# A change to a kernel

A Trainium2 kernel in raw Bass. Each change is traced through the code before it is run; then its result is given, and at the end why.

## The inputs

From the reference program:

~~~python
kernel_name = 'mk_xattn_ffn_d2_seqx_r8_52d185'
~~~

The reference program's inputs, by name, type and shape:

~~~text
x: float32 [4, 256, 256]
ctx_512: float32 [4, 256, 64]
mask_SxS2_bk1: bool [256, 256]
mask_BxS2_bf0: bool [4, 256]
L0_xattn_Wq: float32 [2048, 256]
L0_xattn_w_kc_q: float32 [16, 128, 192]
L0_xattn_w_kc_kv: float32 [16, 128, 64]
L0_xattn_W_qr: float32 [16, 192, 64]
L0_xattn_W_kr: float32 [16, 64, 64]
L0_xattn_Wo: float32 [256, 2048]
L0_ffn_w_fc: float32 [1024, 256]
L0_ffn_w_proj: float32 [256, 1024]
L1_xattn_Wq: float32 [64, 64]
L1_xattn_bq: float32 [64]
L1_xattn_Wk: float32 [64, 64]
L1_xattn_bk: float32 [64]
L1_ffn_w_router: float32 [256]
L1_ffn_b_router: float32 []
L1_ffn_norm1_w: float32 [256]
L1_ffn_wv: float32 [256, 256]
L1_ffn_bv: float32 [256]
L1_ffn_wo: float32 [256, 256]
L1_ffn_norm2_w: float32 [256]
L1_ffn_w_gate: float32 [256, 704]
L1_ffn_w_up: float32 [256, 704]
L1_ffn_w_down: float32 [704, 256]
~~~

## The kernel

This version passes the check below. Parts that the changes do not touch are left out, as marked.

~~~python
from contextlib import ExitStack
import concourse.bass as bass
from concourse import mybir
ALU = mybir.AluOpType
ACT = mybir.ActivationFunctionType
AX = mybir.AxisListType.X
F32 = mybir.dt.float32
F32R = mybir.dt.float32r
BF16 = mybir.dt.bfloat16
U16 = mybir.dt.uint16
U8 = mybir.dt.uint8
ABSMAX = bass.bass_isa.ReduceOp.absmax
P = 128
B, S, D = 4, 256, 256
TOK = B * S
NT = TOK // P
DK = D // P
H, K, DC, DCQ, R = 16, 128, 64, 192, 64
PAIRS = H // 2
RT = 2 * DCQ // P
CH = 512
FF0 = 4 * D
FT0 = FF0 // P
FF1 = 704
FT1 = -(-FF1 // P)
HK1 = 64
FP8_MAX = 448.0
MASKED = -1.5e38
NUNIT = 2 * B
SLOTS = 12
OUT_BANK = (0, 7, 2, 1)
AHEAD = 4
PREPS = 4
# ... lines 34 to 41 stand in the diff
GROUPS = 2 * PAIRS
STEP = SLOTS // 2
UNIT_AT = {0: 0, 1: 1, 3: 2, 4: 3}
TURN_AFTER = 3
CONTEXT_AT = 17
LAST = STEP * (GROUPS - 1) + CONTEXT_AT + 3
LAST_PAIR = SLOTS * PAIRS
PREP_AT = (1, 5, 7, 11)
SCALE_AT = LAST_PAIR - SLOTS + 3
CAST_AT = LAST_PAIR - 1
def unit_at(s):
    n, k = s // STEP - 2, UNIT_AT.get(s % STEP)
    return 4 * n + k if k is not None and 0 <= n < GROUPS else None
def batch_at(s):
    n, late = divmod(s - CONTEXT_AT, STEP // 2)
    return n if late == 0 and 0 <= n < B * PAIRS else None
def last_pair_at(s):
    n, late = divmod(s - LAST_PAIR - 7, STEP // 2)
    return n if late == 0 and 0 <= n < B else None
HALF = DCQ // 2
Q_BANK = (0, 1, 3, 4, 5, 6)
PIECE = 512
W8_PIECES = 2 * DK * FF0 // PIECE
C_WQ = 0
C_KCQ = C_WQ + 2 * D
C_KCKV = C_KCQ + 2 * DCQ
C_WO = C_KCKV + 2 * DC
C_QR = C_WO + 2 * D
C_KR = C_QR + 2 * DCQ
# ... lines 71 to 81 left out
def build(nc, x, ctx_t, ctx_n, blob, const_a, const_b, wq1_t, wk1_t, attn_mask, key_mask,
          w_fc_t, w_proj_t, small, w_router, wv_t, wo, w_gate, w_up, w_down, out):
    with ExitStack() as ctx:
        def sb(name, shape, dt=F32):
            return ctx.enter_context(nc.sbuf_tensor(name, shape, dt))
        def sem(name):
            return ctx.enter_context(nc.semaphore(name))
# ... lines 89 to 151 left out
        wgu_high = sb("wgu_high", [P, DK, 2 * FF1], F32R)
        wgu_rest = sb("wgu_rest", [P, DK, 2 * FF1], F32R)
        tail_all = sb("tail_all", [P, 2 * 2 * RT * CH])
        qk1 = sb("qk1", [P, NT, S])
        mbias = sb("mbias", [P, NT, S])
        wd = sb("wd", [P, FT1, D])
        wr = sb("wr", [P, D])
        with ExitStack() as attention_only:
# ... lines 160 to 166 left out
            mA = early("mA", [P, 2, S], U8)
            mK = early("mK", [P, B, S], U8)
            wqk1 = early("wqk1", [HK1, 2, HK1])
        weights_only.close()
        wd_high = sb("wd_high", [P, FT1, D], F32R)
        wd_rest = sb("wd_rest", [P, FT1, D], F32R)
        gated_hi = sb("gated_hi", [P, FT1, CH], F32R)
        gated_lo = sb("gated_lo", [P, FT1, CH], F32R)
# ... lines 175 to 190 left out
        wg = blobs[:, 0:DK * FF1].rearrange("p (a b) -> p a b", a=DK)
        wu = blobs[:, DK * FF1:2 * DK * FF1].rearrange("p (a b) -> p a b", a=DK)
# ... lines 193 to 195 left out
        bank = [ctx.enter_context(nc.psum_tensor(f"bank{i}", [P, 512], F32)) for i in range(8)]
# ... lines 197 to 200 left out
        d_x, d_ca, d_cb, d_ctx, d_small, d_mask = (sem(n) for n in
                                                    ("d_x", "d_ca", "d_cb", "d_ctx", "d_small", "d_mask"))
# ... lines 203 to 211 left out
        norm_ready, gate_done = sem("norm_ready"), sem("gate_done")
        turned = sem("turned")
        turned_copied = sem("turned_copied")
        qk_ready, qk_copied = sem("qk_ready"), sem("qk_copied")
        kv_turned, kv_ready, kva_ready = (sem(n) for n in ("kv_turned", "kv_ready", "kva_ready"))
        prep_ready, w1_high, w1_parts = sem("prep_ready"), sem("w1_high"), sem("w1_parts")
        wqk_ready = sem("wqk_ready")
        wkvo_ready = sem("wkvo_ready")
        turned_high = sem("turned_high")
        rot_ready, joined = sem("rot_ready"), sem("joined")
        ctx1_here, q_ready = sem("ctx1_here"), sem("q_ready")
        u_ready, u_copied = sem("u_ready"), sem("u_copied")
        scores_ready, max_ready, probs_ready = sem("scores_ready"), sem("max_ready"), sem("probs_ready")
        probsT_ready, probsT_copied = sem("probsT_ready"), sem("probsT_copied")
        sum_turned, normed, pv_ready, cT_copied = sem("sum_turned"), sem("normed"), sem("pv_ready"), sem("cT_copied")
        attn_ready, x1_ready = sem("attn_ready"), sem("x1_ready")
        wmax_ready, wmax_turned, wdiag_ready = sem("wmax_ready"), sem("wmax_turned"), sem("wdiag_ready")
        wmax_here, wscale_ready, wcast_ready, w8_ready = (sem(n) for n in
                                                         ("wmax_here", "wscale_ready", "wcast_ready", "w8_ready"))
        pad_ready, turned_max, cast_ready = sem("pad_ready"), sem("turned_max"), sem("cast_ready")
        everywhere = sem("everywhere")
        inv_ready, v_ready, x8_ready = sem("inv_ready"), sem("v_ready"), sem("x8_ready")
        m_ready = sem("m_ready")
        x8T_ready, x8T_copied = sem("x8T_ready"), sem("x8T_copied")
        z_ready, z_copied = sem("z_ready"), sem("z_copied")
        hscale_ready = sem("hscale_ready")
        square_ready, h8_ready = sem("square_ready"), sem("h8_ready")
        z2_ready, step_ready = sem("z2_ready"), sem("step_ready")
        mlp_ready, x2_ready = sem("mlp_ready"), sem("x2_ready")
# ... lines 241 to 247 stand in the diff
        h2_ready = sem("h2_ready")
        gate_ready, silu_ready, act_ready = sem("gate_ready"), sem("silu_ready"), sem("act_ready")
        down_ready, y_ready, base_ready = sem("down_ready"), sem("y_ready"), sem("base_ready")
        base_added, shifted_ready = sem("base_added"), sem("shifted_ready")
        v_first, shift3_ready = sem("v_first"), sem("shift3_ready")
        gated_high, gated_low = sem("gated_high"), sem("gated_low")
        wd_rounded, wd_low, down_taken = sem("wd_rounded"), sem("wd_low"), sem("down_taken")
        ident = ca[:, A_ID:A_ID + P]
        cosq = cb[:, B_CQ:B_CQ + RT * S].rearrange("p (r s) -> p r s", r=RT)
        sinq = cb[:, B_SQ:B_SQ + RT * S].rearrange("p (r s) -> p r s", r=RT)
        def w_view(f, start, n, parts=2):
            return wb[f % NBLOB][:, start:start + parts * n].rearrange("p (h n) -> p h n", h=parts)
        def w1_parts_of(w, i, folded):
            heads = folded[:, 0:2 * DCQ].rearrange("p (h u n) -> p h u n", h=2, u=2)
            shared = w[:, i, 2 * P:3 * P].rearrange("p (u h n) -> p h u n", u=2, h=2)
            return ((w[:, i, 0:2 * P].rearrange("p (h u n) -> p h u n", h=2, u=2), heads[:, :, :, 0:DC]),
                    (shared, heads[:, :, :, DC:HALF]))
        def w8_piece(j):
            half, lo = j // (W8_PIECES // 2), j % (W8_PIECES // 2) * PIECE
            dst = (wfc8, wpr8)[half][:].rearrange("p a b -> p (a b)")
            return half, (wst, wst2)[half][:, lo:lo + PIECE], dst[:, lo:lo + PIECE], \
                bf_m[:].rearrange("p a t -> p (a t)")[:, j % 4 * PIECE:(j % 4 + 1) * PIECE]
        def q_bank(m):
            return bank[Q_BANK[m]] if m < QSTEPS else pq
        def rots(n):
            return rot_low[n % 2][:], rot_up[:], rot_z[n % 2][:]
        def hbuf(t):
            return h_rows[:, t, :]
        def atbuf(t):
            return at_rows[:, t, :]
        def res_bank(t):
            return bank[t]
        def vo_bank(i):
            return (bank[1][:, 0:D], bank[3][:, 0:D], bank[1][:, D:2 * D])[i]
        def silu(n):
            return tails[0][:, n % 2, 0, :]
        def gatedT(ft):
            return [tails[0][:, 0, 1, :], tails[0][:, 0, 2, :], tails[0][:, 1, 1, :], tails[0][:, 1, 2, :],
                    tails[1][:, 0, 0, :], tails[1][:, 0, 1, :]][ft][0:rows_of(ft), :]
        def rows_of(ft):
            return min(P, FF1 - ft * P)
        def gate_bank(n):
            return bank[2 * GATE_PAIR[n]]
        def up_bank(n):
            return bank[2 * GATE_PAIR[n] + (n % FT1 < FT1 - 1)]
        def down_bank(t):
            return bank[DOWN_BANK[t]]
# ... lines 295 to 301 stand in the diff
            x_v = x.rearrange("(t p) d -> p t d", p=P)
            sp.dma_start(xs[:, 0:4, :], x_v[:, 0:4, :]).then_inc(d_x, 16)
            sp.dma_start(xs[:, 4:8, :], x_v[:, 4:8, :]).then_inc(d_x2, 16)
            sp.dma_start(ident, const_a[:, 0:A_CN]).then_inc(d_id, 16)
            sp.dma_start(wb[0][:, 0:C_KCKV], blob[0][:, 0:C_KCKV]).then_inc(d_first, 16)
            sp.dma_start(cb[:], const_b).then_inc(d_cb, 16)
            sp.dma_start(wb[0][:, C_KCKV:BLOB], blob[0][:, C_KCKV:BLOB]).then_inc(d_blob[0], 16)
            sp.dma_start(ca[:, A_CN:CA], const_a[:, A_CN:CA]).then_inc(d_ca, 16)
            sp.dma_start(ctxn, ctx_n.rearrange("(t p) d -> p t d", p=P)).then_inc(d_ctx, 16)
            sp.dma_start(wb[1], blob[1]).then_inc(d_blob[1], 16)
            sp.dma_start(sm[:], small).then_inc(d_small, 16)
            sp.wait_ge(turned, 4)
            sp.dma_start(wst.rearrange("p (k f) -> p k f", k=DK),
                         w_fc_t.rearrange("(k p) f -> p k f", p=P)).then_inc(d_fc, 16)
            sp.wait_ge(kv_ready, 1)
            sp.dma_start(wst2.rearrange("p (k f) -> p k f", k=FT0),
                         w_proj_t.rearrange("(k p) f -> p k f", p=P)).then_inc(d_pr, 16)
            for f in range(NBLOB, PAIRS):
                sp.wait_ge(prep_ready, PREPS * (f - NBLOB + 1))
                sp.dma_start(wb[f % NBLOB], blob[f]).then_inc(d_blob[f % NBLOB], 16)
            sp.wait_ge(prep_ready, PREPS * PAIRS)
            sp.dma_start(wg, w_gate.rearrange("(k p) f -> p k f", p=P)).then_inc(d_gate, 16)
            sp.dma_start(wu, w_up.rearrange("(k p) f -> p k f", p=P)).then_inc(d_gate, 16)
            sp.wait_ge(scores_ready, NUNIT * PAIRS)
            sp.dma_start(ctx1[:], ctx_t).then_inc(ctx1_here, 16)
            sp.dma_start(wqk1[:, 0, :], wq1_t).then_inc(d_wqk1, 16)
            sp.dma_start(wqk1[:, 1, :], wk1_t).then_inc(d_wqk1, 16)
            sp.dma_start(mA[:], attn_mask.rearrange("(a p) s -> p a s", p=P)).then_inc(d_mask, 16)
            sp.dma_start(mK[:].rearrange("p b s -> p (b s)"),
                         key_mask.rearrange("(o b) s -> o (b s)", o=1).to_broadcast([P, TOK])).then_inc(d_mask, 16)
# ... lines 332 to 334 left out
            full = FF1 // P
            sp.dma_start(wd[:, 0:full, :],
                         w_down[0:full * P, :].rearrange("(k p) f -> p k f", p=P)).then_inc(d_ffn1, 16)
            sp.dma_start(wd[0:FF1 - full * P, full, :], w_down[full * P:FF1, :]).then_inc(d_ffn1, 16)
# ... lines 339 to 344 left out
        def _(pool):
            steps = [0]
            def in_order(ins):
                steps[0] += 1
                ins.then_inc(pool_step, 1)
                pool.wait_ge(pool_step, steps[0])
# ... lines 351 to 373 left out
            kt = bf_m[:].rearrange("p a t -> p (a t)").bitcast(F32)[:, 0:NT * DC].rearrange("p (b a d) -> p b a d", b=B, a=2)
            cx = ctxn.rearrange("p (b a) d -> p b a d", b=B)
            kv_rows = kva[:]
            ka = kv_rows.rearrange("p (b a) d -> p b a d", b=B)
# ... lines 378 to 380 left out
            for a in range(2):
                pool.tensor_tensor(ka[:, :, a, :], cx[:, :, a, :], cosn[:, a, :].unsqueeze(1).to_broadcast([P, B, DC]),
                                   ALU.mult)
                for lo, other in ((0, hd), (hd, 0)):
                    ins = pool.tensor_tensor(kt[:, :, a, lo:lo + hd], cx[:, :, a, other:other + hd],
                                             sinn[:, a, lo:lo + hd].unsqueeze(1).to_broadcast([P, B, hd]), ALU.mult)
            in_order(ins)
            pool.tensor_tensor(kv_rows, kv_rows, kt.rearrange("p b a d -> p (b a) d"), ALU.add).then_inc(kva_ready, 1)
            join(0, 0)
            join(0, 1)
            join(0, 2)
            join(1, 0)
            join(1, 1)
            join(1, 2)
            for s in range(SLOTS, LAST + 1):
                m = s // 2
                if unit_at(s - 1) is not None:
                    norm_probs(unit_at(s - 1))
                if s % 2 == 1 and m < ALLQ:
                    join(m // RT, m % RT)
            pool.wait_ge(d_small, 16)
            pool.wait_ge(rot_ready, ALLQ)
            for k in range(DK):
                in_order(pool.memset(bvb[:, k, :], 1.0))
                ins = pool.tensor_scalar(bvb[:, k, :], bvb[:, k, :], sm[:, M_BV + k:M_BV + k + 1], None, ALU.mult)
            ins.then_inc(bvb_ready, 1)
            pool.wait_ge(d_mask, 32)
            in_order(pool.tensor_scalar(ktmp[:].rearrange("p (b s) -> p b s", b=B), mK[:], MASKED, None,
                                        ALU.mult))
# ... lines 410 to 428 stand in the diff
                    .then_inc(wgu_low, 1)
            def powers(n, gr, a, o):
                lo, hi = gr * NT // 2, (gr + 1) * NT // 2
                power(n, a[:, lo:hi], minus_half[:, lo:hi], o[:, lo:hi])
            def shifted_tiles(gr):
                pool.wait_ge(vo_copied, 3)
                pool.wait_ge(square_ready, NT)
                for t in range(gr * NT // 2, (gr + 1) * NT // 2):
                    pool.wait_ge(norm_ready, NT + t + 1)
                    pool.tensor_tensor(atbuf(t), xn[:, t, :], bvo, ALU.add).then_inc(shifted_ready, 1)
            powers(4, 0, c_ve, c_y)
            powers(5, 0, c_ve, c_y)
            powers(6, 0, c_q, c_y1)
            shifted_tiles(0)
            powers(7, 0, c_ve, c_y)
            powers(8, 1, c_ve, c_y)
            powers(9, 1, c_ve, c_y)
            powers(10, 1, c_q, c_y1)
            shifted_tiles(1)
            powers(11, 1, c_ve, c_y)
            pool.wait_ge(norm_ready, 2 * NT)
            pool.wait_ge(h2_ready, NT)
            for gr in range(2):
                lo, hi = gr * NT // 2, (gr + 1) * NT // 2
                pool.tensor_tensor(qk1[:, lo:hi, :], xs[:, lo:hi, :], xn[:, lo:hi, :], ALU.add).then_inc(base_ready, 1)
        @block.scalar
        def _(act):
            def turned_copy(first, dst, done, parts):
                for n, i in enumerate(parts):
# ... lines 458 to 474 left out
            for t in range(4, NT):
                act.activation(xn[:, t, :], xs[:, t, :], ACT.Identity, bias=negmean[:, t:t + 1],
                               scale=rstd[:, t:t + 1]).then_inc(norm_ready, 1)
# ... lines 478 to 493 left out
            for s in range(SLOTS, LAST + 1):
# ... lines 495 to 519 left out
                if slot - 1 in (PREP_AT[0], PREP_AT[2]) and f + 1 < PAIRS:
                    fold_copy(f + 1, PREP_AT.index(slot - 1))
                n = batch_at(s)
                if n is not None:
                    g, b = n // B, n % B
                    act.wait_ge(pv_ready, n + 1)
                    act.copy(cT[:, g, b * S:(b + 1) * S], pV[b % 2][:, 0:S]).then_inc(cT_copied, 1)
                if 0 <= s - CAST_AT < W8_PIECES:
                    j = s - CAST_AT
                    half, src, _, step = w8_piece(j)
                    act.wait_ge(wscale_ready, 1)
                    if j >= 4:
                        act.wait_ge(w8_ready, j - 3)
                    act.activation(step, src, ACT.Abs, scale=wsi20[:, half:half + 1])
                    act.activation(src, src, ACT.Copy, scale=wsi[:, half:half + 1]).then_inc(wcast_ready, 1)
            def step_size(t):
                if t:
                    act.wait_ge(v_ready, t)
                else:
                    act.wait_ge(v_first, 1)
                act.activation(steps_x[:, t, :], xn[:, t, :], ACT.Abs, scale=2.0 ** 20).then_inc(m_ready, 1)
            def round_gate(i):
                act.wait_ge(d_gate, 32)
                w, cols = wgu_parts[i]
                act.copy(wgu_high[:, :, cols], w).then_inc(wgu_rounded, 1)
            def qk_copy(b):
                act.wait_ge(qk_ready, 4 + b + 1)
                act.activation(qk1[:, 2 * b:2 * b + 2, :].rearrange("p a s -> p (a s)"), bank[QK_BANK[b]][:], ACT.Copy,
                               scale=float(HK1) ** -0.5).then_inc(qk_copied, 1)
            def x8T_copies(c):
                act.wait_ge(x8T_ready, c + 1)
                for k in range(DK):
                    act.copy(x8T[:, k, c * CH:(c + 1) * CH],
                             bank[4 + 2 * c + k][:].bitcast(BF16)[:, 0:CH]).then_inc(x8T_copied, 1)
            def z_square(n):
                c, ft = n // FT0, n % FT0
# ... lines 556 to 561 stand in the diff
                    n = 2 * i + c
                    act.wait_ge(qk_ready, n + 1)
                    act.activation(proj1[:, i, c * CH:(c + 1) * CH], bank[4 + n][0:HK1, :], ACT.Identity,
                                   bias=sm[0:HK1, M_BQ + i:M_BQ + i + 1]).then_inc(qk_copied, 1)
            for k in range(DK):
                act.wait_ge(vo_ready, k + 1)
                act.activation(wvo[:, k, :], vo_bank(k), ACT.Copy,
                               scale=sm[:, M_N1 + k:M_N1 + k + 1]).then_inc(vo_copied, 1)
            act.wait_ge(vo_ready, 3)
            act.copy(bvo, vo_bank(2)).then_inc(vo_copied, 1)
            step_size(0)
            step_size(1)
            step_size(2)
            step_size(3)
            step_size(4)
            step_size(5)
            round_gate(0)
            round_gate(1)
            x8T_copies(0)
            step_size(6)
            step_size(7)
            round_gate(2)
            round_gate(3)
            x8T_copies(1)
            for n in range(2 * FT0):
                z_square(n)
            act.wait_ge(hscale_ready, 1)
            act.wait_ge(w8_ready, W8_PIECES)
            act.wait_ge(mbias_ready, 1)
            act.wait_ge(z2_ready, 2 * FT0)
            for t in range(NT):
# ... lines 593 to 599 left out
                ins = act.activation(m, r, ACT.Copy, scale=sc[:, 1:2])
# ... lines 601 to 604 left out
                act.activation(v, r, ACT.Copy, scale=sc[:, 0:1]).then_inc(square_ready, 1)
# ... lines 606 to 614 left out
            for p, k in wd_parts:
                act.copy(wd_high[p, k, :], wd[p, k, :]).then_inc(wd_rounded, 1)
            softmax(0)
            def norm_rows(c):
                act.wait_ge(shift3_ready, c + 1)
                for t in range(4 * c, 4 * c + 4):
                    act.activation(xn[:, t, :], xs[:, t, :], ACT.Identity, bias=negmean[:, t:t + 1],
                                   scale=rstd[:, t:t + 1]).then_inc(norm_ready, 1)
            def tail_copy(c):
                for k in range(DK):
                    act.wait_ge(turned, 6 + 4 * c + k + 1)
                    act.activation(tail_hi[:, k, :], bank[4 + 2 * c + k][:], ACT.Copy,
                                   scale=sm[:, M_N2 + k:M_N2 + k + 1]).then_inc(tail_high, 1)
            norm_rows(0)
            turned_copy(4, tailT, turned_copied, (0, 1))
            def h_squares(c):
                for t in range(4 * c, 4 * c + 4):
                    act.wait_ge(h_ready, t + 1)
                    act.activation(mbias[:, t, :], hbuf(t), ACT.Square, accum_out=ssq[:, t:t + 1]).then_inc(ssq_ready, 1)
# ... lines 634 to 636 left out
            def silus(n):
                m = rows_of(n % FT1)
                act.wait_ge(gate_ready, n + 1)
                if n >= 2:
                    act.wait_ge(act_ready, n - 1)
                act.activation(silu(n)[P - m:P, :], gate_bank(n)[0:m, :], ACT.Silu).then_inc(silu_ready, 1)
            def high_part(n):
                c, ft = n // FT1, n % FT1
                act.wait_ge(act_ready, n + 1)
                if c:
                    act.wait_ge(down_ready, 4)
                act.copy(gated_hi[0:rows_of(ft), ft, :], gatedT(ft)).then_inc(gated_high, 1)
# ... lines 649 to 677 left out
        def _(dve):
            steps = [0]
            def in_order(ins):
                steps[0] += 1
                ins.then_inc(dve_step, 1)
                dve.wait_ge(dve_step, steps[0])
# ... lines 684 to 696 left out
            def normalise(t):
                return dve.tensor_scalar(xn[:, t, :], xs[:, t, :], mv[:, t, 0:1], rstd[:, t:t + 1],
                                         ALU.subtract, ALU.mult)
            def w1_low(f, i):
                dve.wait_ge(w1_high, 2 * f + i + 1)
                for (to, src), (high, _) in zip(w1_parts_of(w1[f % 2][1], i, fold_bank(f, i)),
                                                w1_parts_of(w1[f % 2][0], i, fold_bank(f, i))):
                    ins = dve.tensor_tensor(to, src, high.bitcast(F32), ALU.subtract)
                ins.then_inc(w1_parts, 1)
            def turned_low(i):
                dst = (i % 2, slice((i // 2) * CH, (i // 2 + 1) * CH))
                dve.wait_ge(turned_high, i + 1)
                dve.tensor_tensor(xnT[1][:, dst[0], dst[1]], bank[4 + i][:], xnT[0][:, dst[0], dst[1]].bitcast(F32),
                                  ALU.subtract).then_inc(turned_copied, 1)
# ... lines 711 to 770 left out
            for s in range(SLOTS, LAST + 1):
# ... lines 772 to 807 left out
                if 0 <= s - CAST_AT - 1 < W8_PIECES:
# ... lines 809 to 811 left out
                    in_order(dve.scalar_tensor_tensor(out=src, in0=step, scalar=1.5 * 2.0 ** 14, in1=src,
                                                      op0=ALU.max, op1=ALU.subtract))
                    dve.scalar_tensor_tensor(out=dst, in0=step, scalar=1.5 * 2.0 ** 14, in1=src,
                                             op0=ALU.max, op1=ALU.subtract).then_inc(w8_ready, 1)
# ... lines 816 to 818 left out
            in_order(x1_tiles(B - 2))
            for t in range(NT - 2):
                dve.bn_aggr(mv[:, t, :], stats[:, t, :])
            dve.wait_ge(attn_ready, B)
            dve.tensor_tensor(xs[:, NT - 2:NT, :].rearrange("p t d -> p (t d)"), bank[OUT_BANK[B - 1]][:],
                              xs[:, NT - 2:NT, :].rearrange("p t d -> p (t d)"), ALU.add).then_inc(x1_ready, 1)
            dve.wait_ge(x1_ready, B)
# ... lines 826 to 837 left out
            dve.tensor_tensor(spread[:, 0, :], spread[:, 0, :], mean, ALU.subtract)
            in_order(dve.tensor_tensor(spread[:, 1, :], mean, spread[:, 1, :], ALU.subtract))
# ... lines 840 to 856 left out
            for t in range(NT):
                dve.wait_ge(m_ready, t + 1)
                in_order(dve.scalar_tensor_tensor(out=xn[:, t, :], in0=steps_x[:, t, :], scalar=1.5 * 2.0 ** 14,
                                                  in1=xn[:, t, :], op0=ALU.max, op1=ALU.subtract))
                dve.scalar_tensor_tensor(out=x8[:, t, :], in0=steps_x[:, t, :], scalar=1.5 * 2.0 ** 14, in1=xn[:, t, :],
                                         op0=ALU.max, op1=ALU.subtract).then_inc(x8_ready, 1)
            for n in range(2 * FT0):
                c, ft = n // FT0, n % FT0
                dve.wait_ge(z_ready, n + 1)
                dve.tensor_scalar(relu[:, ft, c * CH:(c + 1) * CH], bank[n % 4][:], 0.0, 0.0, ALU.max, ALU.max,
# ... lines 867 to 895 left out
            def gate_scores(gr):
                for t in range(*groups[gr]):
                    dve.scalar_tensor_tensor(out=xn[:, t, :], in0=xs[:, t, :], scalar=mv[:, t, 0:1], in1=qk1[:, t, :],
                                             op0=ALU.subtract, op1=ALU.mult).then_inc(gate_done, 1)
            def mask_scores(gr):
# ... lines 901 to 903 left out
                for t in range(lo, hi):
                    ins = dve.scalar_tensor_tensor(out=xn[:, t, :], in0=xn[:, t, :], scalar=rstd[:, t:t + 1],
                                                   in1=mbias[:, t, :], op0=ALU.mult, op1=ALU.add)
# ... lines 907 to 915 left out
                    dve.scalar_tensor_tensor(out=xs[:, t, :], in0=xn[:, t, :], scalar=c_r[:, t:t + 1],
                                             in1=xs[:, t, :], op0=ALU.mult, op1=ALU.add).then_inc(x3_ready, 1)
            def x3_statistics(gr):
                lo, hi = groups[gr]
                for t in range(lo, hi):
                    dve.wait_ge(x3_ready, t + 1)
                    ins = dve.bn_stats(stats[:, t, :], xs[:, t, :])
                in_order(ins)
                aggregate(5 + 4 * gr, lo, hi)
                in_order(dve.reciprocal(c_q[:, lo:hi], c_ve[:, lo:hi]))
                in_order(dve.tensor_tensor(c_q[:, lo:hi], c_q[:, lo:hi], mv[:, lo:hi, 1], ALU.mult))
                dve.tensor_scalar(c_q[:, lo:hi], c_q[:, lo:hi], 1e-6, None, ALU.add).then_inc(variance_ready, 1)
            def norm_tiles(gr):
                lo, hi = groups[gr]
                newton(5 + 4 * gr, rstd, lo, hi)
                for t in range(lo, hi):
                    normalise(t).then_inc(norm_ready, 1)
            def h_tile(t):
                dve.wait_ge(res_ready, t + 1)
                dve.wait_ge(shifted_ready, t + 1)
                dve.scalar_tensor_tensor(out=hbuf(t), in0=res_bank(t)[:, 0:D], scalar=r1[:, t:t + 1],
                                         in1=atbuf(t), op0=ALU.mult, op1=ALU.add).then_inc(h_ready, 1)
            def h_square(gr):
                lo, hi = groups[gr]
                dve.wait_ge(ssq_ready, hi)
                dve.tensor_scalar(c_ve[:, lo:hi], ssq[:, lo:hi], 1.0 / D, 1e-6, ALU.mult,
                                  ALU.add).then_inc(variance_ready, 1)
            def h2_tiles(gr):
                lo, hi = groups[gr]
# ... lines 945 to 950 stand in the diff
                                         op0=ALU.max, op1=ALU.subtract).then_inc(step_ready, 1)
            def h8_second(t):
                dve.wait_ge(step_ready, t + 1)
                dve.scalar_tensor_tensor(out=h8[:, :, t * P:(t + 1) * P],
                                         in0=hm[t % 3].rearrange("p (f s) -> p f s", f=FT0), scalar=1.5 * 2.0 ** 14,
                                         in1=hv[t % 3].rearrange("p (f s) -> p f s", f=FT0),
                                         op0=ALU.max, op1=ALU.subtract).then_inc(h8_ready, 1)
            def h8_tile(t):
                h8_first(t)
                h8_second(t)
            dve.wait_ge(z2_ready, 2 * FT0)
            dve.wait_ge(mbias_ready, 1)
            in_order(dve.tensor_scalar(hv[0].rearrange("p (f s) -> p f s", f=FT0), relu[:, :, 0:P], sc[:, 0:1], None,
                                       ALU.mult))
            for t in range(3):
                h8_tile(t)
            x2_tile(0)
            h8_tile(3)
            x2_tile(1)
            h8_tile(4)
            x2_tile(2)
            in_order(x2_tile(3))
            aggregate(4, 0, half)
            dve.wait_ge(mbias_ready, 1)
            dve.wait_ge(qk_copied, 6)
            gate_scores(0)
            mask_scores(0)
            largest(0)
            h8_tile(5)
            x3_sums(0)
            x3_statistics(0)
            x2_tile(4)
            newton(5, rstd, 0, half)
            dve.scalar_tensor_tensor(out=negmean[:, 0:half], in0=mv[:, 0:half, 0], scalar=-1.0, in1=rstd[:, 0:half],
                                     op0=ALU.mult, op1=ALU.mult).then_inc(shift3_ready, 1)
            h8_tile(6)
            x2_tile(5)
            dve.wait_ge(variance_ready, 6)
            newton(6, r1, 0, half, of=(c_q, c_y1))
            h_tile(0)
            h8_first(7)
            for t in range(1, half):
                h_tile(t)
# ... lines 994 to 999 stand in the diff
            def tail_lows(c):
                for k in range(DK):
                    dve.wait_ge(tail_high, 2 * c + k + 1)
                    dve.scalar_tensor_tensor(out=tail_lo[:, k, :], in0=bank[4 + 2 * c + k][:],
                                             scalar=sm[:, M_N2 + k:M_N2 + k + 1], in1=tail_hi[:, k, :].bitcast(F32),
                                             op0=ALU.mult, op1=ALU.subtract).then_inc(tail_low, 1)
            in_order(x2_tile(7))
            aggregate(8, half, NT)
            tail_lows(0)
            dve.wait_ge(qk_copied, 8)
# ... lines 1010 to 1019 stand in the diff
                m = rows_of(ft)
                dve.wait_ge(silu_ready, n + 1)
                dve.tensor_tensor(gatedT(ft), up_bank(n)[P - m:P, :], silu(n)[P - m:P, :],
                                  ALU.mult).then_inc(act_ready, 1)
            def low_part(n):
                c, ft = n // FT1, n % FT1
                m = rows_of(ft)
                dve.wait_ge(gated_high, n + 1)
                dve.tensor_tensor(gated_lo[0:m, ft, :], gatedT(ft), gated_hi[0:m, ft, :].bitcast(F32),
                                  ALU.subtract).then_inc(gated_low, 1)
            def add_base(t):
                dve.tensor_tensor(hbuf(t), hbuf(t), xs[:, t, :], ALU.add).then_inc(base_added, 1)
            def routes():
                dve.wait_ge(d_router, 16)
                for t in range(NT):
                    ins = dve.scalar_tensor_tensor(out=wst2[:, t * D:(t + 1) * D], in0=xn[:, t, :], scalar=1.0,
                                                   in1=wr[:], op0=ALU.mult, op1=ALU.mult,
                                                   accum_out=score[:, t:t + 1])
                in_order(ins)
                in_order(dve.tensor_scalar(routed[:], score[:], sm[:, M_BR:M_BR + 1], 0.0, ALU.add, ALU.is_gt))
            def take(t):
                dve.wait_ge(down_ready, t + 1)
                dve.wait_ge(base_added, t + 1)
                dve.tensor_tensor(hbuf(t), down_bank(t)[:, 0:D], hbuf(t), ALU.add).then_inc(down_taken, 1)
            def choose(t):
                dve.wait_ge(down_taken, t + 1)
                dve.wait_ge(base_ready, t // half + 1)
                dve.copy_predicated(qk1[:, t, :], routed[:, t:t + 1].to_broadcast([P, D]), hbuf(t))\
                    .then_inc(y_ready, 1)
            gated(0)
            x3_statistics(1)
            gated(1)
            newton(9, rstd, half, NT)
            dve.scalar_tensor_tensor(out=negmean[:, half:NT], in0=mv[:, half:NT, 0], scalar=-1.0, in1=rstd[:, half:NT],
                                     op0=ALU.mult, op1=ALU.mult).then_inc(shift3_ready, 1)
            dve.wait_ge(variance_ready, 10)
            newton(10, r1, half, NT, of=(c_q, c_y1))
            gated(2)
            gated(3)
            low_part(0)
            low_part(1)
# ... lines 1061 to 1066 stand in the diff
            h_square(1)
            low_part(4)
            low_part(5)
            dve.wait_ge(variance_ready, 11)
            newton(11, r2, half, NT)
            h2_tiles(1)
            for t in range(half):
                add_base(t)
            tail_lows(1)
            for t in range(half):
                take(t)
            routes()
            gated(6)
            choose(0)
            choose(1)
            gated(7)
            low_part(6)
            choose(2)
            choose(3)
            gated(8)
            low_part(7)
            for t in range(half, NT):
                add_base(t)
            gated(9)
            low_part(8)
            gated(10)
            low_part(9)
            low_part(10)
            gated(11)
# ... lines 1096 to 1100 left out
        def _(pe):
# ... lines 1102 to 1207 left out
            def context(n):
                b = n % B
# ... lines 1210 to 1220 left out
            def project_ahead(n):
                t, f = n // (PAIRS - 1), n % (PAIRS - 1)
                if f == 0:
                    pe.wait_ge(cT_copied, B * (PAIRS - 1) + t // 2 + 1 - B)
# ... lines 1225 to 1234 left out
            def project_last(i):
                pe.wait_ge(cT_copied, B * (PAIRS - 1) + i + 1)
# ... lines 1237 to 1261 left out
            for s in range(SLOTS, LAST + 1):
# ... lines 1263 to 1273 left out
                if slot in PREP_AT and f + 1 < PAIRS:
                    prep(f + 1, PREP_AT.index(slot))
# ... lines 1276 to 1298 left out
            project_last(B - 1)
            pe.wait_ge(x1_ready, B)
# ... lines 1301 to 1323 left out
            def expand(n):
                c, ft = n // FT0, n % FT0
                if ft == 0:
# ... lines 1327 to 1329 left out
                for k in range(DK):
                    ins = pe.matmul(bank[n % 4][:], wfc8[:, k, ft * P:(ft + 1) * P],
# ... lines 1332 to 1349 left out
            pe.wait_ge(bvb_ready, 1)
# ... lines 1351 to 1373 left out
            for b in range(1, B):
# ... lines 1375 to 1377 left out
            def contract(t):
                pe.wait_ge(h8_ready, t + 1)
                if t >= 2:
                    pe.wait_ge(x2_ready, t - 1)
                for ft in range(FT0):
                    ins = pe.matmul(bank[6 + t % 2][:, 0:D], h8[:, ft, t * P:(t + 1) * P], wpr8[:, ft, :],
                                    start=(ft == 0), stop=(ft == FT0 - 1))
                ins.then_inc(mlp_ready, 1)
            def turn_norm(c):
                turn(1, lambda t: xn[:, t, :], norm_ready, NT, (2 * c, 2 * c + 1))
            def attend(c):
                pe.wait_ge(turned_copied, 6 + 2 * c)
                for t in range(4 * c, 4 * c + 4):
                    for k in range(DK):
                        ins = pe.matmul(res_bank(t)[:, 0:D], tailT[:, k, t * P:(t + 1) * P], wvo[:, k, :],
                                        start=(k == 0), stop=(k == DK - 1))
                    ins.then_inc(res_ready, 1)
            contract(0)
            for t in range(1, 5):
                keep_busy(6, 3)
                contract(t)
            keep_busy(28, 3)
            contract(5)
            keep_busy(24, 3)
            pe.wait_ge(qk_copied, 8)
            turn_norm(0)
            contract(6)
            attend(0)
            contract(7)
# ... lines 1407 to 1430 stand in the diff
                ins.then_inc(gate_ready, 1)
            def down(t, fts):
# ... lines 1433 to 1438 stand in the diff
                return ins
            def down_two(t):
                down(t, range(FT1 - 1))
                down(t + 1, range(FT1 - 1))
# ... lines 1443 to 1463 stand in the diff
def tables(np):
    def sincos(dim):
        expo = np.arange(0, dim, 2, dtype=np.float32) / np.float32(dim)
        inv = (1 / (10000.0 ** expo.astype(np.float64)).astype(np.float32)).astype(np.float32)
        f = np.repeat(np.arange(S, dtype=np.float32)[:, None] * inv[None, :], 2, axis=1).astype(np.float64)
        return np.sin(f).astype(np.float32), np.cos(f).astype(np.float32)
    sin_q, cos_q = sincos(DCQ)
    own, rest = np.arange(DC), np.tile(np.arange(DC, HALF), 2)
    cos_t, sin_t = cos_q.T, sin_q.T
    cos_rows = [np.concatenate([cos_t[i], cos_t[i + HALF]]) for i in (own, own, rest)]
    sin_rows = [np.concatenate([sin_t[i + HALF], -sin_t[i]]) for i in (own, own, rest)]
    const_b = np.concatenate(cos_rows + sin_rows, axis=1)
    sin_k, cos_k = sincos(DC)
    sign = np.where(np.arange(DC) < DC // 2, np.float32(-1), np.float32(1))
    sin_k = sin_k * sign
    row = lambda a: a.reshape(2, P, DC).transpose(1, 0, 2).reshape(P, 2 * DC)
    const_a = np.concatenate([np.eye(P, dtype=np.float32), row(cos_k), row(sin_k)], axis=1)
    return np.ascontiguousarray(const_a), np.ascontiguousarray(const_b)
def kernel(x, ctx_512, mask_SxS2_bk1, mask_BxS2_bf0, L0_xattn_Wq, L0_xattn_w_kc_q, L0_xattn_w_kc_kv,
           L0_xattn_W_qr, L0_xattn_W_kr, L0_xattn_Wo, L0_ffn_w_fc, L0_ffn_w_proj, L1_xattn_Wq, L1_xattn_bq,
           L1_xattn_Wk, L1_xattn_bk, L1_ffn_w_router, L1_ffn_b_router, L1_ffn_norm1_w, L1_ffn_wv, L1_ffn_bv,
           L1_ffn_wo, L1_ffn_norm2_w, L1_ffn_w_gate, L1_ffn_w_up, L1_ffn_w_down):
    import numpy as np
    import concourse.bacc as bacc
    from concourse.bass_utils import run_bass_kernel_spmd
    a = np.asarray
    by_col = a(ctx_512).reshape(TOK, DC).T
    def paired(w):
        return w.reshape(PAIRS, 2, w.shape[1], w.shape[2]).transpose(0, 2, 1, 3).reshape(PAIRS, w.shape[1], -1)
# ... lines 1493 to 1527 left out
    return r.results[0]["out"].reshape(B, S, D)
~~~

## The check

Each version is built for the chip and then run in the instruction-level simulator with its race detector on. The run must end, and the outputs must be finite and agree with the reference within bounds. A version can fail by a data race, a semaphore race, a deadlock, NaN or inf, wrong values, a read of memory that it has not written, or a refusal by the build. The simulator fills memory that was never written with NaN and refuses most reads of bytes that still belong to an earlier tile.

## Change 1, to the kernel above

~~~diff
--- before.py
+++ after.py
@@ -34,8 +34,9 @@
 WARM = 24
 PROBS = 3
 QK_BANK = (0, 2, 4, 5)
-GATE_PAIR = (0, 1, 2, 0, 1, 0, 1, 0, 1, 0, 1, 0)
-GATED_FIRST = (0, 0, 0, 1, 2, 4, 5, 6, 7, 8, 9, 10)
+GATE_PAIR = (0, 1, 2, 3, 0, 1, 1, 0, 1, 0, 1, 0)
+GATED_FIRST = (0, 0, 0, 0, 1, 2, 6, 5, 7, 8, 9, 10)
+WD_CUT = (3, FT1 - 1, FT1)
 DOWN_BANK = (4, 5, 0, 1, 4, 5, 6, 7)
 QSTEPS = 2 * RT
 ALLQ = PAIRS * QSTEPS
@@ -241,7 +242,7 @@
         mbias_ready = sem("mbias_ready")
         gated_ready, soft_ready, x3_ready = sem("gated_ready"), sem("soft_ready"), sem("x3_ready")
         vo_ready, vo_copied = sem("vo_ready"), sem("vo_copied")
-        bvb_ready, d_gate = sem("bvb_ready"), sem("d_gate")
+        bvb_ready, d_gate, mask_scaled = sem("bvb_ready"), sem("d_gate"), sem("mask_scaled")
         wgu_rounded, wgu_low = sem("wgu_rounded"), sem("wgu_low")
         tail_high, tail_low = sem("tail_high"), sem("tail_low")
         res_ready, h_ready, ssq_ready = sem("res_ready"), sem("h_ready"), sem("ssq_ready")
@@ -295,7 +296,8 @@
         full = (FT1 - 1) * P
         wgu_parts = [(w[:, :, lo:hi], slice(to, to + hi - lo)) for w, tos in ((wg, (0, 2 * full)), (wu, (full, full + FF1)))
                      for (lo, hi), to in zip(((0, full), (full, FF1)), tos)]
-        wd_parts = ((slice(0, P), slice(0, FF1 // P)), (slice(0, FF1 % P), slice(FF1 // P, FT1)))
+        wd_parts = ((slice(0, P), slice(0, WD_CUT[0])), (slice(0, P), slice(WD_CUT[0], WD_CUT[1])),
+                    (slice(0, FF1 % P), slice(WD_CUT[1], FT1)))
         block = ctx.enter_context(nc.Block())
         @block.sync
         def _(sp):
@@ -410,19 +412,22 @@
             def mask_rows(b):
                 mb = mbias[:, 2 * b:2 * b + 2, :]
                 kb = ktmp[:, b * S:(b + 1) * S].unsqueeze(1).to_broadcast([P, 2, S])
-                in_order(pool.tensor_scalar(mb, mA[:], MASKED, None, ALU.mult))
+                if b < 2:
+                    in_order(pool.tensor_scalar(mb, mA[:], MASKED, None, ALU.mult))
+                else:
+                    pool.wait_ge(mask_scaled, b - 1)
                 return pool.tensor_tensor(mb, mb, kb, ALU.add)
             for b in range(2):
                 mask_rows(b)
             power(3, c_ve[:], minus_half[:], c_y[:])
+            for b in range(2, B):
+                ins = mask_rows(b)
+            ins.then_inc(mbias_ready, 1)
             pool.wait_ge(inv_ready, 1)
             for t in range(1, NT):
                 pool.tensor_scalar(xn[:, t, :], xs[:, t, :], negmean[:, t:t + 1], xscale[:, t:t + 1],
                                    ALU.add, ALU.mult).then_inc(v_ready, 1)
             pool.wait_ge(x8_ready, NT)
-            for b in range(2, B):
-                ins = mask_rows(b)
-            ins.then_inc(mbias_ready, 1)
             for i, (w, cols) in enumerate(wgu_parts):
                 pool.wait_ge(wgu_rounded, i + 1)
                 pool.tensor_tensor(wgu_rest[:, :, cols], w, wgu_high[:, :, cols].bitcast(F32), ALU.subtract)\
@@ -556,6 +561,9 @@
                 act.wait_ge(z_copied, n + 1)
                 r = relu[:, ft, c * CH:(c + 1) * CH]
                 act.activation(r, r, ACT.Square).then_inc(z2_ready, 1)
+            act.wait_ge(d_mask, 32)
+            for b in range(2, B):
+                act.activation(mbias[:, 2 * b:2 * b + 2, :], mA[:], ACT.Copy, scale=MASKED).then_inc(mask_scaled, 1)
             act.wait_ge(d_small, 16)
             for i in range(2):
                 for c in range(2):
@@ -945,6 +953,11 @@
                 dve.wait_ge(h_ready, hi)
                 for t in range(lo, hi):
                     dve.tensor_scalar(atbuf(t), hbuf(t), r2[:, t:t + 1], None, ALU.mult).then_inc(h2_ready, 1)
+            def wd_part(i):
+                p, k = wd_parts[i]
+                dve.wait_ge(wd_rounded, i + 1)
+                dve.tensor_tensor(wd_rest[p, k, :], wd[p, k, :], wd_high[p, k, :].bitcast(F32),
+                                  ALU.subtract).then_inc(wd_low, 1)
             def h8_first(t):
                 dve.wait_ge(square_ready, t + 1)
                 dve.scalar_tensor_tensor(out=hv[t % 3], in0=hm[t % 3], scalar=1.5 * 2.0 ** 14, in1=hv[t % 3],
@@ -994,6 +1007,7 @@
             h8_second(7)
             x2_tile(6)
             h_square(0)
+            wd_part(0)
             dve.wait_ge(variance_ready, 7)
             newton(7, r2, 0, half)
             h2_tiles(0)
@@ -1010,10 +1024,7 @@
             gate_scores(1)
             mask_scores(1)
             largest(1)
-            dve.wait_ge(wd_rounded, 2)
-            for p, k in wd_parts:
-                dve.tensor_tensor(wd_rest[p, k, :], wd[p, k, :], wd_high[p, k, :].bitcast(F32),
-                                  ALU.subtract).then_inc(wd_low, 1)
+            wd_part(1)
             x3_sums(1)
             def gated(n):
                 c, ft = n // FT1, n % FT1
@@ -1061,6 +1072,7 @@
             gated(4)
             low_part(2)
             low_part(3)
+            wd_part(2)
             gated(5)
             for t in range(half, NT):
                 h_tile(t)
@@ -1407,24 +1419,26 @@
             pe.wait_ge(wgu_low, 4)
             keep_busy(8, 4)
             turn(2, atbuf, h2_ready, 0, (0, 1))
-            def gate_up(n):
-                c, ft = n // FT1, n % FT1
-                m = rows_of(ft)
+            def gate_outs(n):
+                ft = n % FT1
+                if ft == FT1 - 1:
+                    return ((gate_bank(n)[:], slice(2 * full, 2 * full + P)),)
+                return ((gate_bank(n)[:], slice(ft * P, (ft + 1) * P)),
+                        (up_bank(n)[:], slice(full + ft * P, full + (ft + 1) * P)))
+            def gate_high(n):
+                c = n // FT1
                 if GATED_FIRST[n]:
                     pe.wait_ge(act_ready, GATED_FIRST[n])
                 if n == 7:
                     pe.wait_ge(down_taken, 4)
-                if m == P:
-                    outs = ((gate_bank(n)[:], slice(ft * P, (ft + 1) * P)),
-                            (up_bank(n)[:], slice(full + ft * P, full + (ft + 1) * P)))
-                else:
-                    outs = ((gate_bank(n)[:], slice(2 * full, 2 * full + P)),)
-                for o, cols in outs:
+                for o, cols in gate_outs(n):
                     for k in range(DK):
                         pe.wait_ge(tail_high, 2 * c + k + 1)
                         pe.matmul(o, wgu_high[:, k, cols], tail_hi[:, k, :], start=(k == 0), stop=False)
                         pe.matmul(o, wgu_rest[:, k, cols], tail_hi[:, k, :], start=False, stop=False)
-                for o, cols in outs:
+            def gate_low(n):
+                c = n // FT1
+                for o, cols in gate_outs(n):
                     for k in range(DK):
                         pe.wait_ge(tail_low, 2 * c + k + 1)
                         ins = pe.matmul(o, wgu_high[:, k, cols], tail_lo[:, k, :], start=False, stop=(k == DK - 1))
@@ -1433,6 +1447,7 @@
                 for ft in fts:
                     m = rows_of(ft)
                     pe.wait_ge(gated_low, FT1 * (t // 4) + ft + 1)
+                    pe.wait_ge(wd_low, [ft < cut for cut in WD_CUT].index(True) + 1)
                     ins = product(down_bank(t)[:, 0:D], (gated_hi[0:m, ft, (t % 4) * P:(t % 4 + 1) * P],
                                                          gated_lo[0:m, ft, (t % 4) * P:(t % 4 + 1) * P]),
                                   (wd_high[0:m, ft, :], wd_rest[0:m, ft, :]), ft == 0, ft == FT1 - 1)
@@ -1443,21 +1458,22 @@
                 for i in range(2):
                     down(t + i, (FT1 - 1,)).then_inc(down_ready, 1)
             pe.wait_ge(h_ready, 4)
-            for n in range(5):
-                gate_up(n)
             pe.wait_ge(x2_ready, NT)
+            for n in range(FT1):
+                gate_high(n)
+                gate_low(n)
+            pe.wait_ge(act_ready, 4)
             turn_norm(1)
-            gate_up(5)
-            pe.wait_ge(act_ready, 3)
+            pe.wait_ge(act_ready, 4)
             attend(1)
-            pe.wait_ge(wd_low, 2)
             pe.wait_ge(h_ready, 6)
             down_two(0)
             turn(2, atbuf, h2_ready, 0, (2, 3))
             for t in (2, 3):
                 down(t, range(FT1)).then_inc(down_ready, 1)
             for n in range(6, 2 * FT1):
-                gate_up(n)
+                gate_high(n)
+                gate_low(n)
             down_two(4)
             for t in (6, 7):
                 down(t, range(FT1)).then_inc(down_ready, 1)
~~~

### Trace

1. The hunks, in order.
 - Constants: `GATE_PAIR` = (0,1,2,3,0,1,1,0,1,0,1,0) and `GATED_FIRST` = (0,0,0,0,1,2,6,5,7,8,9,10) change; `WD_CUT` = (3,5,6) is new.
 - Semaphore `mask_scaled` is new.
 - `wd_parts` goes from two parts to three: k 0..2, k 3..4, k 5 (64 rows).
 - Pool: for b = 2, 3 the scaling of `mA` moves to ScalarE. Their add and `mbias_ready` move ahead of `inv_ready`.
 - ScalarE: two Copy activations write `mbias[:, 4:8, :]`.
 - VectorE: `wd_part(i)` is called after `h_square(0)`, after `largest(1)` and before `gated(5)`.
 - PE: `gate_up` is split into `gate_high`/`gate_low`. `down` waits on `wd_low` per ft. All six first-half gates run before `turn_norm(1)`, and the `x2_ready` wait moves ahead of them.

2. Mask operands. `act.activation(mbias[...], mA[:], ACT.Copy, scale=MASKED)` has a uint8 SBUF input [P,2,256] and an fp32 SBUF output of the same shape. The values are 0 or -1.5e38. After the add the lowest is -3e38, inside fp32 range. ScalarE waits `d_mask` 32, which is both mask DMAs at 16 each. This closes.

3. Mask ordering. Can Pool add before the scale lands? b=2 waits `mask_scaled` 1 and b=3 waits 2, each incremented by the activation itself. `ktmp` was written under `in_order`. Each b touches its own rows, so the new cross-engine write-read pair is ordered.

4. Can Pool and ScalarE block each other here? ScalarE needs `d_mask`, which Sync issues after `scores_ready` reaches NUNIT*PAIRS. The activations sit before the `proj1` activations and `step_size(0)`, so they need none of Pool's `v_ready`. Pool reaches them after `power(3, ...)`. No printed wait makes a cycle.

5. Did `mbias_ready` stand for more than the masks? Formerly it also implied `x8_ready` NT. ScalarE waits it together with `z2_ready` 2*FT0, and VectorE does too before writing `hv[0]`. The z work comes after x8, so the lost implication is still carried. The mask readers (Pool's own reads of `mK` and `mA` and its add, and ScalarE's read of `mA`) finish before `mbias_ready`, so later reuse of the early buffers stays ordered.

6. Gate banks, first half. n=0..3 use banks (0,1), (2,3), (4,5), (6,7). n=4 uses (0,1). n=5 uses bank 2 alone, as `up_bank(5)` is `bank[2*1+0]`.
 - Banks 0..3 held `attend(0)`; `pe.wait_ge(h_ready, 4)` covers its readers.
 - Banks 4,5 held the turned h2 tiles. `gate_low(0)` waits `tail_low` 2 before `gate_high(2)` is issued, and `tail_lows` waits `tail_high`, so both readers are done.
 - Banks 6,7 held `contract(6)` and `contract(7)`. `x2_ready` NT now stands before n=0, which closes them.
 - n=4 waits `act_ready` 1 and n=5 waits 2. `gated(n)` waits `silu_ready` n+1, so one value covers both readers.

7. Accumulation groups. `gate_high` starts with k==0 per output bank, and `gate_low` stops at k==1. Gate and up use separate banks. For ft=5 there is a single group of 128 columns at 2*full. No second start falls in an open group's bank.

8. `turn_norm(1)` writes banks 6,7, which n=3 used. The new `pe.wait_ge(act_ready, 4)` before it means `gated(3)` has finished reading. `attend(1)` writes 4..7: n=2 is covered by the same wait, and the transposes in 6,7 by `turned_copied` 8.

9. Does `act_ready` 4 before `turn_norm(1)` close a cycle? VectorE runs `gated(2)`, `gated(3)` before `h_tile(4..7)`, so its order needs nothing from `attend(1)`. Its preceding wait is `variance_ready` 10, whose Pool work follows `x3_statistics(1)`, not `turn_norm(1)`. ScalarE must issue `silus(2)` and `silus(3)` before it blocks on the turned tiles. The call order there lies in omitted lines 649 to 677, so the printed code leaves this open. No printed line shows the opposite order.

10. Down banks. `down_two(0)` uses banks 4,5 after `h_ready` 6, so the `attend(1)` results there are read. `turn(2,..,(2,3))` writes 6,7 on `h2_ready`, after `h_tile(6)`, `h_tile(7)`. `down(2)`, `down(3)` use banks 0,1, last used by n=4. `down_two(0)` already waited `gated_low` 5, which implies `gated(4)` finished. n=5 in bank 2 is untouched.

11. Second half. n=6 (2,3) waits 6, so `gated(5)` has read bank 2. n=7 (0,1) waits 5 and `down_taken` 4. n=8 waits 7 against n=6, n=9 waits 8 against n=7, n=10 waits 9 against n=8, n=11 waits 10 against n=9. `down(4..7)` use 4..7: 4,5 were taken by `down_taken` 4; 6,7 were read by `tail_high`/`tail_low` 4, waited in the second-half gates. All match.

12. `tail_hi` reuse. `tail_copy(1)` waits `turned` 11, 12, posted by transposes issued after all six first gates. The Trainium skill states that TensorE matmuls complete in program order, so the old contents have been consumed.

13. `wd` parts. The index expression gives ft 0..2 → 1, ft 3..4 → 2, ft 5 → 3. VectorE issues parts 0, 1, 2 in that order, each after `wd_rounded` i+1, and ScalarE increments three times before `softmax(0)`. Part 2 stands before `gated(5)`. `down_two(0)` needs ft 5 only in its second loop, and nothing VectorE waits on before part 2 needs `down`. Part 2 covers 64 rows, matching `m = rows_of(5)`.

14. Can the early `wd_part(0)` overwrite live bytes? `wd_rest` is allocated after `weights_only.close()`. At the new place `x2_tile(6)` and `h_tile(3)` have run, so `contract(6)` and `attend(0)` are complete; `contract(7)` may still read `h8` and `wpr8`. What `weights_only` held is in omitted lines. `wd_high`, allocated just before `wd_rest`, is already written before `softmax(0)`, while contracts run. Nothing printed puts `h8` or `wpr8` under `wd_rest`.

15. Weighing. Every printed bank reuse has a matching wait, and the new reads follow their writers. The riskiest new access is gate n=3 in banks 6,7 followed by `turn_norm(1)` there, closed by `x2_ready` NT and `act_ready` 4. What remains open is the hidden ScalarE order (a hang) and the hidden overlap of `wd_rest` (a race). The forecast is a pass.

Verdict before the run: it passes the check (chance of passing: 70 in 100).

### Result

The version passed the check. It also gave the right result on a Trainium2 chip.

## Why change 1 passed

A near version failed with a data race:

~~~text
PsumBankConflict: PSUM bank conflict (core 0): DVE READ(bank4) and the earlier PE WRITE(bank4) both use PSUM bank 4, partitions 0-31, and nothing orders them: the earlier instruction is PE instruction #1322 and engine DVE is only synchronized with PE instructions through #1298.
Prior Instruction I-4485 :  PE Matmult out=[dt.float32@bank4_set:[[512, 128], [1, 512]]] in=[dt.float32r@tail_hi_set+512:[[1024, 128], [1, 512]], dt.float32r@wgu_rest_set+1664:[[2816, 128], [1, 128]]] start_tensor_calc=False stop_tensor_calc=False tile_size=(128, 128) tile_position=(0, 0) 
[cut]
~~~

From that version to this one:

~~~diff
--- before.py
+++ after.py
@@ -1020,9 +1020,9 @@
             in_order(x2_tile(7))
             aggregate(8, half, NT)
+            tail_lows(0)
             dve.wait_ge(qk_copied, 8)
             gate_scores(1)
             mask_scores(1)
             largest(1)
-            tail_lows(0)
             wd_part(1)
             x3_sums(1)
@@ -1460,13 +1460,10 @@
             pe.wait_ge(h_ready, 4)
             pe.wait_ge(x2_ready, NT)
-            for n in range(4):
-                gate_high(n)
-            for n in range(4):
-                gate_low(n)
-            for n in (4, 5):
+            for n in range(FT1):
                 gate_high(n)
                 gate_low(n)
             pe.wait_ge(act_ready, 4)
             turn_norm(1)
+            pe.wait_ge(act_ready, 4)
             attend(1)
             pe.wait_ge(h_ready, 6)
~~~

The place most easily broken is banks 4 and 5. `turn(2, atbuf, h2_ready, 0, (0, 1))` fills them, ScalarE's `tail_copy(0)` and VectorE's `tail_lows(0)` read them, and `gate_high(2)` writes them, as `gate_up(2)` did before the change, because `GATE_PAIR[2]` is 2. `gate_high(2)` waits only `tail_high`, since `GATED_FIRST[2]` is 0, and this covers ScalarE's read. VectorE's read is covered by `pe.wait_ge(tail_low, 2 * c + k + 1)` in `gate_low`: with `gate_high(n)` and `gate_low(n)` in one loop, `gate_low(0)` waits for `tail_low` 2 before the PE queue reaches `gate_high(2)`.

The near version issued `gate_high(0..3)` before any `gate_low`, so no `tail_low` wait preceded that write. Its message fits exactly: `wgu_rest_set+1664` is 1408 + 256, so k = 1 and ft = 2; `tail_hi_set+512` is k = 1; the output is bank4. That is `gate_high(2)` against a VectorE read, likely the one in `tail_lows(0)`.

The rule is in the message: two engines may not both use one PSUM bank, in the same partitions, when nothing orders them. The Trainium skill gives the same rule per bank and 32-partition quadrant, as a hardware error. The near version on a chip: not run.

The trace in hindsight. The forecast was right. Step 6 decided it: "`gate_low(0)` waits `tail_low` 2 before `gate_high(2)` is issued" is the very order whose absence raised the near version's message. The recounted numbers hold: the `GATED_FIRST` waits in steps 6 and 11, `turned` 11 and 12, `turned_copied` 8, and the `wd_low` values 1, 2, 3. Step 9 (ScalarE's order of `silus` before the turned copies) and step 14 (what lies under `wd_rest`) rested on left-out lines; the passing run shows no deadlock and no race there. Step 15 named `gate` n=3 in banks 6,7 as the riskiest access; the near version instead failed on bank 4, which step 6 had closed.

To carry over. When a matmul group is split into an early and a late half, or its PSUM bank is reassigned, list every engine still reading that bank and check that a wait for each stands on the PE queue before the first write, since a wait in the late half may have been protecting a later group.
